# A change to a kernel

A Trainium2 kernel in raw Bass. Each change is traced through the code before it is run; then its result is given, and at the end why.

## The kernel

This version passes the check below. Parts that the changes do not touch are left out, as marked.

~~~python
import numpy as np
import concourse.bass as bass
from concourse import mybir
from contextlib import ExitStack
from itertools import zip_longest
P = 128
B, S, D = 4, 512, 128
NI = S // P
NT = B * NI
SC = 77
SK = SC + SC % 2
MASK_W = (SC + 3) // 4
G, HG, HR = 4, 4, 32
# ... lines 14 to 18 left out
NEG = -float(2 ** 100)
# ... lines 20 to 32 left out
for _n, _w in (("ident", P), ("causal", S // 2), ("cumul", P), ("cos", NI * 8), ("sin", NI * 8),
# ... lines 34 to 83 left out
        return ("free", self.earlier[tile]) if self.earlier[tile] else None
# ... lines 85 to 88 left out
    def made(self, name, *events):
        name = f"{self.engine}_{name}"
        self.latest = (name, self.table.step(name, 1, events))
        return self.table.sem(name), 1
# ... lines 93 to 108 left out
    def then_inc(self, *a):
        return self
# ... lines 111 to 115 left out
def interleaved(items):
    order, live = [], []
    for item in items + [[]]:
        live.append((item, 0))
        while live:
            now = [phases[n] for phases, n in reversed(live) if phases]
            for row in zip_longest(*(now[:1] + now[3:] + now[1:3])):
                for part in row:
                    order += part or []
# ... lines 125 to 128 left out
def beside(*phases):
    return [sum((part or [] for part in row), []) for row in zip_longest(*phases)]
# ... lines 131 to 145 left out
def cross_steps(n):
# ... lines 147 to 197 left out
                        [("apply", "g1", 0, b)], [("turn", "g1", 0, b)], [("gate", b)]]
        if u["proj"]:
            return s + [[("out_turn", "u", n, b)], [("out_project", "u", n, b)], [("unit_end", n, b)]]
        return s + [[("add_o", n, b), ("unit_end", n, b)]]
    def route(b):
        return in_rows((1, ("choose", b, 0)), (2, ("choose", b, 1)), (6, ("choose", b, 2)), (7, ("rank", b)),
                       (8, ("place", b)), *[(9 + i, ("scatter", b, i)) for i in range(NI)])
    def quantised(b):
        quantise = [("quantise", b, k) for k in range(3)]
        if b > 1:
            return [[[]]] * b + [
                in_rows((3, ("stats", "f2", 0, b)), (5, ("apply", "f2", 0, b)), *zip((7, 9, 11), quantise)),
                in_rows((1, ("turn", "f2", 0, b)), (3, ("f2_matmul", b)), (6, ("stats", "in", 0, b)), (10, ("apply", "in", 0, b)))]
        head = [[("stats", "f2", 0, b)], [("apply", "f2", 0, b)] + quantise]
        tail = [[], [], [("turn", "f2", 0, b)], [("f2_matmul", b)], [("stats", "in", 0, b)], [("apply", "in", 0, b)]]
        if b:
            return [head, tail]
        tail += [[("stats", "s", 0, b), ("variance", "s", 0, b)], [("apply", "s", 0, b)], [], [("turn", "s", 0, b)],
                 [("qkv", 0, b, 0)], [("qkv", 0, b, 1), ("bias_o", 0)]]
        return [head, tail, [[("rotate", 0, b, k)] for k in range(6)] + [[("cut_q", 0, b)], [("cut_k", 0, b)]]]
    if n == 3:
        items = [[prepare(b), scores(b), attend(b)] for b in range(B)]
        items[1][1] = beside(items[1][1], [[("clear", k)] for k in range(CLEARS)])
        for b, item in enumerate(items):
            more = quantised(b)
            item += [finish(b) + more[0]] + more[1:]
        return items
# ... lines 225 to 230 stand in the diff
    for row, step in placed:
        rows[row].append(step)
    return rows
def self_steps(l):
    def normalise(b):
        return in_rows((6, ("stats", "s", l, b)), (8, ("variance", "s", l, b)), (12, ("apply", "s", l, b)))
    def project_in(b):
        return in_rows((0, ("turn", "s", l, b)), (4, ("qkv", l, b, 0)), (8, ("qkv", l, b, 1)))
    def rotate(b, *rows):
        return in_rows(*[(row, ("rotate", l, b, k)) for k, row in rows])
    def prepare(b, g):
        if (l, b, g) == (0, 0, 0):
            return in_rows((11, ("qk_turn", l, b, g)))
        if (l, b) == (0, 0) and g < 3:
            return beside(in_rows((8, ("qk_turn", l, b, g))),
                          in_rows((0, ("stats", "s", l, 1)), (2, ("variance", "s", l, 1)), (4, ("apply", "s", l, 1)),
                                  (8, ("turn", "s", l, 1)), (10, ("qkv", l, 1, 0)), (12, ("qkv", l, 1, 1)))
                          if g == 1 else rotate(1, *[(k, 3 * k) for k in range(5)]))
        if b == 0 and l:
            return beside(in_rows((8, ("qk_turn", l, b, g))),
                          [in_rows((4, ("turn", "s", l, 1)), (10, ("qkv", l, 1, 0))),
                           [],
                           beside(in_rows((0, ("qkv", l, 1, 1))), rotate(1, (0, 2), (1, 4), (2, 7), (3, 10))),
                           beside(rotate(1, (4, 1), (5, 3)), in_rows((6, ("cut_q", l, 1))))][g])
        phase, c = in_rows((8, ("qk_turn", l, b, g))), b + 1
        if b and g == 0:
            phase = beside(in_rows((2, ("cut_k", l, b))), phase)
# ... lines 258 to 283 left out
    begin = in_rows((0, ("stats", "s", l, 0)), (0, ("variance", "s", l, 0)), (2, ("apply", "s", l, 0)), (4, ("turn", "s", l, 0)),
# ... lines 285 to 288 left out
    return begin, [turned], items
# ... lines 290 to 296 left out
def program_order():
# ... lines 298 to 315 left out
    for l in range(NL):
# ... lines 317 to 328 left out
        every += [item + last_experts(b) for b, item in enumerate(feed)] if l == NL - 1 else feed
# ... lines 330 to 358 left out
def build(nc, io):
    F32, BF, I32, FR = mybir.dt.float32, mybir.dt.bfloat16, mybir.dt.int32, mybir.dt.float32r
    U8, I8 = mybir.dt.uint8, mybir.dt.int8
    ALU, ACT, AX = mybir.AluOpType, mybir.ActivationFunctionType, mybir.AxisListType
    ORDER = program_order()
    with ExitStack() as ctx:
        T = Table(nc, ctx)
        def sb(name, shape, dt=F32):
            return ctx.enter_context(nc.sbuf_tensor(name, shape, dt))
# ... lines 368 to 375 left out
        down1 = A[:, 4096:6144].rearrange("p (e c d) -> p e c d", e=E8, c=2)
        k_tok = A[:, 0:2048].rearrange("p (t h r) -> p t h r", t=NI, h=16)
        y = A[:, 6144:8192].rearrange("p (t d) -> p t d", t=NT)
        v_self = bufs("v_self", 3, lambda n: (A[:, 1536 * n + 2048:1536 * n + 3584] if n < 2 else sb("v_third", [P, 1536])[:, :])
                      .rearrange("p (t c) -> p t c", t=NI))
        unit_w = bufs("unit_w", 2, lambda n: sb(f"unit_w{n}", [P, U_W]))
        att_w = bufs("att_w", 1, lambda n: sb("att_w", [P, L_ATT]))[0]
        ffn_w = bufs("ffn_w", 1, lambda n: sb("ffn_w", [P, L_FFN]))[0]
        x = sb("x", [P, NT, D])
        hT = sb("hT", [P, B, S])
        hn = bufs("hn", 2, lambda n: sb(f"hn{n}", [P, NI, D]))
        kx = sb("kx", [P, HG, G, B * SK], FR)
        vx = sb("vx", [P, B, 8 * VPAIR])
        q_g = bufs("q_g", 4, lambda n: sb(f"q_g{n}", [P, 2, S], FR))
        prob = bufs("prob", 6, lambda n: sb(f"prob{n}", [P, 2 * S]))
        oT = bufs("oT", 2, lambda n: sb(f"oT{n}", [P, S]))
        o_tok = bufs("o_tok", 2, lambda n: sb(f"o_tok{n}", [P, NI, D]))
        hid = bufs("hid", 2, lambda n: sb(f"hid{n}", [P, 4, S]))
        bias_q_raw = sb("bias_q", [P, NT * SK // 2])
        masked_q = bufs("masked_q", AHEAD, lambda n: sb(f"masked_q{n}", [P, 2, S], FR))
        masked_k = bufs("masked_k", 2, lambda n: sb(f"masked_k{n}", [P, 2, HG, SK], FR))
        alive = sb("alive", [P, NT])
        bias_q = bias_q_raw[:, :].bitcast(BF).rearrange("p (t k) -> p t k", t=NT)
        k_extra = bias_q_raw[:, 0:G * SK].rearrange("p (g k) -> p g k", g=G)
        qkv = sb("qkv", [P, NI, 3 * D])
        h1 = bufs("h1", 2, lambda n: qkv[:, :, D * n + D:D * n + 2 * D])
        normed = {"hn": hn, "h1": h1}
        blank = v_self[2][:, 0, 0:D]
# ... lines 404 to 409 stand in the diff
        mats = sb("mats", [P, MAT_W])
        ub = sb("ub", [P, 8, G])
        ubs = sb("ubs", [P, 8, G])
        ctxT = sb("ctxT", [P, B, SK])
        expert_b = sb("expert_b", [E8, D])
        wq8_words = sb("wq8", [P, D // 4], I32)
        wqb = sb("wqb", [P, D], BF)
        moments = bufs("moments", 3, lambda n: sb(f"moments{n}", [P, NI * 9]))
        rstd = bufs("rstd", 3, lambda n: sb(f"rstd{n}", [P, NI]))
        f2_hid = bufs("f2_hid", 2, lambda n: A[:, 5120 + S * n:5120 + S * n + S].rearrange("p (i d) -> p i d", i=NI))
        f2_scale = bufs("f2_scale", 2, lambda n: sb(f"f2_scale{n}", [P, 2 * NI]))
        f2_q = bufs("f2_q", 1, lambda n: bias_q_raw[:, G * SK:G * SK + S // 2].bitcast(BF))
        recip = sb("recip", [P, NI * 2 * HG])
        comb = sb("comb", [P, NT, E8])
        small = sb("small", [P, 16])
        mask_rows = {name: nc.dram_tensor(f"mask_{name}", (SC, B, S), F32) for name in MASK_AFTER}
        slots_in, slots_out = (nc.dram_tensor(name, (SLOTS + SPARE, D), F32) for name in ("slots_in", "slots_out"))
        maxima = [sb(f"maxima{n}", [P, NI, HG]) for n in range(2)]
        def ps(name, shape):
            return ctx.enter_context(nc.psum_tensor(name, shape, F32))
        flat = comb[:, :, :].rearrange("p t e -> p (t e)")
        share = flat[:, 0:2 * NT].rearrange("p (k t) -> p k t", k=2)
        slot = flat[:, 2 * NT:4 * NT].bitcast(I32).rearrange("p (k t) -> p k t", k=2)
        xT = bufs("xT", 3, lambda n: hT[:, :, :].rearrange("p b s -> p (b s)")[:, ES * n:ES * n + ES])
        ys = bufs("ys", 3, lambda n: A[:, 6144 + ES * n:6144 + ES * n + ES])
        wide = bufs("wide", 3, lambda n: ps(f"wide{n}", [P, 2 * S]))
        acc = bufs("acc", 2, lambda n: ps(f"acc{n}", [P, S]))
# ... lines 437 to 440 left out
        causal = const("causal").bitcast(BF)
# ... lines 442 to 467 left out
        hot_b = wk[:, 6 * W8:7 * W8].bitcast(BF).rearrange("p (k t e) -> p k t e", k=2, e=E8)
        base_b = wk[:, 7 * W8:7 * W8 + E8].bitcast(BF).rearrange("p (k e) -> p k e", k=2)
# ... lines 470 to 472 left out
        def moe_views(b):
# ... lines 474 to 476 left out
            return *four, k[:, 4 * W:4 * W + NI], k[0:E8, S:2 * S], k[:, S // 2:S].bitcast(BF)
# ... lines 478 to 502 left out
        def sync(e):
# ... lines 504 to 548 left out
            def f0_hidden(b, i):
                if (b, i) == (0, 0):
                    for w in need(("blank_rows",)):
                        e.wait_ge(*w)
                    e.dma_start(slots_in[0:SLOTS, :].rearrange("(p c) d -> p c d", p=P),
                                blank.unsqueeze(1).broadcast_to([P, SLOTS // P, D])).then_inc(
                        *landed("clear_slots", ("slots_blank",)))
                    e.dma_start(slots_out[SLOTS:SLOTS + SPARE, :].rearrange("(p c) d -> p c d", p=P),
                                blank.unsqueeze(1).broadcast_to([P, SPARE // P, D])).then_inc(*landed("clear_spare", ("slots_blank",)))
# ... lines 558 to 575 left out
            def fetch(n, b, g, hp):
# ... lines 577 to 581 left out
                if 2 * g + hp < AHEAD:
                    e.dma_start(to[HR:MASKED, :, :].bitcast(F32), mask_rows[name][:, b, :].unsqueeze(1).broadcast_to([SC, 2, S])).then_inc(
# ... lines 584 to 636 left out
        def tensor(e):
            m = Marks(T, "pe")
            need, made = m.need, m.made
            def mm(out, lhsT, rhs, start=True, stop=True, turn=False):
                return e.matmul(out, lhsT, rhs, start=start, stop=stop, is_transpose=turn)
# ... lines 642 to 644 left out
            def mask_turn(name):
                for b in range(B):
# ... lines 647 to 650 left out
                    for i in range(NI):
                        i_mm = mm(s[0:SC, P * i:P * i + P], bias_q[:, NI * b + i, 0:SC], ident_b[:, :])
                    i_mm.then_inc(*made("turn", tile))
            def turn(kind, k, b):
# ... lines 655 to 658 left out
                ends = [("free", held)] if kind != "g1" else []
# ... lines 660 to 663 left out
                i_mm.then_inc(*made("turn", tile, *ends))
# ... lines 665 to 673 left out
            def q_project(n, b):
# ... lines 675 to 681 left out
                ends = [("free", ("unit_w", n))] if n == 0 and b == B - 1 else []
                i_mm.then_inc(*made("project", tile, *ends))
# ... lines 684 to 703 left out
            def scores_max(n, b, g, half):
# ... lines 705 to 709 left out
                for tt in range(2):
                    t = 2 * half + tt
                    bank = s[:, S * tt:S * tt + HG * SK].rearrange("p (i k) -> p i k", i=HG)
                    if masked:
                        mm(bank, ident_b[:, :], bias_q[:, NI * b + t:NI * b + t + 1, :].broadcast_to([P, HG, SK]),
# ... lines 715 to 718 left out
                    i_mm = mm(bank, q[:, P * t:P * t + P], kx[:, :, g, SK * b:SK * b + SK], start=not masked)
                i_mm.then_inc(*made("scores", tile))
            def logits(n, b, g, hp):
# ... lines 722 to 726 left out
                for ii in range(2):
                    i = 2 * hp + ii
                    bank = s[0:SC, S * ii:S * ii + S]
                    if masked:
                        i_mm = mm(bank, masked_k[T.slot("masked_k", keys)][0:MASKED, g % 2, i, 0:SC],
                                  masked_q[T.slot("masked_q", held)][0:MASKED, ii, :])
                    else:
                        i_mm = mm(bank, kx[:, i, g, SK * b:SK * b + SC], q[:, :])
                ends = [("free", held)] if masked else []
                if hp and g % 2:
                    ends += [("free", ("q_g", n, b, g // 2))] + ([("free", keys)] if masked else [])
                i_mm.then_inc(*made("logits", tile, *ends))
            def values(n, b, g):
# ... lines 740 to 746 left out
                for i in range(HG):
                    p = prob[T.slot("prob", ("prob", n, b, g, i // 2))]
                    at0 = head_at(g, i)
                    i_mm = mm(a[HR * i:HR * i + HR, :], vx[0:SC, b, at0:at0 + HR], p[0:SC, S * (i % 2):S * (i % 2) + S],
                              start=g % 2 == 0, stop=g % 2 == 1)
                i_mm.then_inc(*made("values", ("values", n, b, g), ("free", ("prob", n, b, g, 0)),
                                    ("free", ("prob", n, b, g, 1)), *([tile] if g % 2 else [])))
# ... lines 754 to 769 left out
            def out_project(kind, k, b):
# ... lines 771 to 780 left out
                ends = [("free", ("unit_w" if kind == "u" else "att_w", k))] if b == B - 1 else []
                i_mm.then_inc(*made("out", tile, ("free", held), *ends))
# ... lines 783 to 823 left out
            def rank(b):
# ... lines 825 to 832 left out
                if b:
                    i_mm = mm(v, ones, base_b.unsqueeze(2).broadcast_to([P, 2, NI, E8]), start=False)
# ... lines 835 to 872 left out
                s, wt = wide[T.slot("wide", tile)], att_w
                for w in need(T.freed("wide", tile), ("att_w", l), ("turned", "s", l, b)):
                    e.wait_ge(*w)
                for tt in range(2):
                    i = 2 * half + tt
                    i_mm = mm(s[:, S * tt:S * tt + 3 * D], hT[:, b, P * i:P * i + P], wt[:, L_QKV:L_QKV + 3 * D])
                i_mm.then_inc(*made("project", tile))
            def bias_o(l):
                s = wide[T.slot("wide", ("bias_o", l))]
                for w in need(T.freed("wide", ("bias_o", l)), ("att_w", l)):
                    e.wait_ge(*w)
                mm(s[:, 0:P], vec[:, V_BV + l:V_BV + l + 1].broadcast_to([P, P]), att_w[:, L_WO:L_WO + P]).then_inc(
                    *made("project", ("bias_o", l)))
            def qk_turn(l, b, g):
                tile = ("sqk_turn", l, b, g)
                s = wide[T.slot("wide", tile)]
                for w in need(T.freed("wide", tile), ("sq_cut", l, b), ("sk_cut", l, b)):
                    e.wait_ge(*w)
                turn_queries(s[:, 0:S], cut_queries(("sqt", l, b)), g)
                turn_queries(s[:, S:2 * S], k_tok, g).then_inc(*made("q_turn", tile))
            def causal_max(l, b, g, k):
                tile = ("smax", l, b, g, k)
                s, qk = wide[T.slot("wide", tile)], q_g[T.slot("q_g", ("sq", l, b, g))]
                heads_in, blocks = CAUSAL_TILES[k]
                for w in need(T.freed("wide", tile), ("sqk_copied", l, b, g)):
                    e.wait_ge(*w)
                at0 = 0
                for t in blocks:
# ... lines 901 to 908 stand in the diff
                a = acc[T.slot("acc", tile)]
                for w in need(T.freed("acc", tile), ("smax_in", l, b, g)):
                    e.wait_ge(*w)
                turn_queries(a, cut_queries(("sqt", l, b)), g).then_inc(
                    *made("q_turn", tile, *([("free", ("sqt", l, b))] if g == G - 1 else [])))
            def self_logits(l, b, g, j, h0):
                tile = ("slogits", l, b, g, j, h0)
                s, qk = wide[T.slot("wide", tile)], q_g[T.slot("q_g", ("sq", l, b, g))]
                for w in need(T.freed("wide", tile), ("sq_filled", l, b, g)):
                    e.wait_ge(*w)
                for jj in (j,) if j < 2 else (2, 3):
                    for i in (h0, h0 + 1):
                        r, at0 = slice(HR * i, HR * i + HR), S * (i - h0) + (S // 2 if jj == 3 else 0)
                        i_mm = mm(s[:, at0:at0 + S - P * jj], qk[r, 1, P * jj:P * jj + P], qk[r, 0, P * jj:S])
                ends = [("free", ("sq", l, b, g))] if (j, h0) == (2, 2) else []
                i_mm.then_inc(*made("logits", tile, *ends))
            def self_values(l, b, g, j):
                tile = ("o", "s", l, b, g // 2)
                a, vs = acc[T.slot("acc", tile)], v_self[T.slot("v_self", ("vs", l, b))]
                first, last = (g % 2, j) == (0, 0), (g % 2, j) == (1, NI - 1)
                if first:
                    for w in need(T.freed("acc", tile), ("vs", l, b)):
                        e.wait_ge(*w)
                ends = []
                (_, pitch), at_key = self_tile(min(j, 2)), 2 * P if j == 3 else 0
                for i in range(HG):
                    pb = ("sprob", l, b, g, min(j, 2), i // 2 * 2)
                    if i % 2 == 0:
                        ends += [("free", pb)] if j != 2 else []
# ... lines 938 to 941 left out
                    at0 = head_at(g, i)
                    i_mm = mm(a[HR * i:HR * i + HR, P * j:S], vs[:, j, at0:at0 + HR], p, start=(g % 2, j) == (0, 0),
                              stop=last)
                if last:
                    ends += [tile] + ([("free", ("vs", l, b))] if g == G - 1 else [])
                i_mm.then_inc(*made("values", *ends))
# ... lines 948 to 954 left out
            def f3_down(l, b, i):
# ... lines 956 to 963 left out
                if i == NI - 1:
                    ends = [("free", ("ffn_w", l))] if b == B - 1 else []
                    i_mm.then_inc(*made("f3_down", tile, *[("free", held) for _, held in f3_hidden_tiles(l, b)], *ends))
# ... lines 967 to 983 left out
            def m_spread(b, pair):
# ... lines 985 to 988 left out
                for k in range(2):
                    x8 = 2 * pair + k
                    i_mm = mm(s[:, S * k:S * k + S], ident_b[:, x8:x8 + 1].broadcast_to([P, P]), hot_t)
# ... lines 992 to 1004 left out
                if pair == E8 // 2 - 1:
                    hot_t = moe_views(b)[5]
                    for w in need(("m_hot_t", b)):
                        e.wait_ge(*w)
                    for i in range(NI):
                        i_mm = mm(a[:, P * i:P * i + P], hot_t[:, P * i:P * i + P], expert_b[:, :], start=False, stop=i == NI - 1)
                    i_mm.then_inc(*made("moe", tile))
            do = dict(mask_turn=mask_turn, turn=turn, kv_project=kv_project, q_project=q_project, q_turn=q_turn,
                      q_full=q_full, max=scores_max, logits=logits, values=values, o_turn=o_turn, out_turn=out_turn,
                      out_project=out_project, f0_attn=f0_attn, f0_hidden=f0_hidden, f0_down=f0_down, f0_next=f0_next,
                      gate=gate, rank=rank, f1_turn=f1_turn, f1_hidden=f1_hidden, f1_down=f1_down, f2_matmul=f2_matmul,
                      qkv=qkv_project, bias_o=bias_o, qk_turn=qk_turn, causal_max=causal_max, self_full=self_full,
                      self_logits=self_logits, self_values=self_values, f3_hidden=f3_hidden, f3_down=f3_down,
                      m_route=m_route, m_turn=m_turn, m_spread=m_spread, m_experts=m_experts)
            for kind, *at in ORDER:
                if kind in do:
                    do[kind](*at)
                yield
        def vector(e):
            m = Marks(T, "dve")
            need, made, own = m.need, m.made, m.own
            def high_part(out, src):
                return e.tensor_scalar(out.bitcast(I32), src.bitcast(I32), HIGH, None, ALU.bitwise_and)
            for w in need(("blank",)):
                e.wait_ge(*w)
            for i in range(2):
                for g in range(G):
                    e.tensor_copy(kx[:, i, g, :], small[:, 0:1].broadcast_to([P, B * SK])).then_inc(*made("begin"))
            for w in need(("const",)):
                e.wait_ge(*w)
            e.tensor_copy(ident_b[:, :], ident).then_inc(*made("begin"))
            e.tensor_copy(cumul_b[:, 0:P], const("cumul")).then_inc(*made("begin"))
            e.memset(cumul_b[:, P:2 * P], 1.0).then_inc(*made("begin"))
            for w in need(("context",)):
                e.wait_ge(*w)
            for n in range(8):
                e.tensor_scalar(ubs[:, n, :], ub[:, n, :], const("kscale4" if n in (1, 2) else "kscale8"), None,
                                ALU.mult).then_inc(*made("begin", ("begun", "dve")))
            yield
            def find_alive(name):
                if name == "l0":
                    for w in need(own(), ("begun", "pool"), ("mask",)):
                        e.wait_ge(*w)
                    e.tensor_scalar(bias_q[:, :, 0:SC], mask_raw, 0.0, NEG, ALU.is_equal, ALU.mult).then_inc(
                        *made("mask", ("mask_q", "l0"), ("free", raw0)))
                after = {"l0": None, "l1": ("q_alive", 0, B - 1), "l3": ("q_alive", 2, B - 1)}[name]
                for w in need(own(), after):
                    e.wait_ge(*w)
                e.tensor_reduce(alive[:, :], bias_q[:, :, 0:SC], AX.X, ALU.max).then_inc(*made("mask"))
                for w in need(own()):
                    e.wait_ge(*w)
                e.tensor_scalar(alive[:, :], alive[:, :], 0.0, None, ALU.is_equal).then_inc(*made("mask", ("alive", name)))
            def stats(kind, k, b):
                if (kind, k, b) == ("u", 3, 0):
                    return variance(kind, k, b)
                stream, ready, _, _, _ = norm_of(kind, k, b)
                src = hn[T.slot("hn", ("hn", "f0", 0, b))] if stream == "h1" else tiles(streams[stream], b)
                mo = moments[T.slot("moments", ("moments", kind, k, b))]
                st = mo[:, 0:6 * NI].rearrange("p (i c) -> p i c", i=NI)
                for w in need(own(), ready):
                    e.wait_ge(*w)
                for i in range(NI):
# ... lines 1067 to 1075 left out
            def variance(kind, k, b):
# ... lines 1077 to 1088 left out
                if rms:
# ... lines 1090 to 1092 left out
                    e.scalar_tensor_tensor(out=ve, in0=ve, scalar=eps, in1=var, op0=ALU.add, op1=ALU.add).then_inc(
                        *made("stats", ("variance", kind, k, b)))
                else:
                    e.tensor_scalar(ve, var, eps, None, ALU.add).then_inc(*made("stats", ("variance", kind, k, b)))
            def apply(kind, k, b):
# ... lines 1098 to 1104 left out
                if held is None:
                    dst, free, ends = tiles(y, b), [("stored_slots", x8) for x8 in range(E8)], [("y", 0, b)]
                else:
                    dst, ends = normed[held[0]][T.slot(*held)], []
                    free = [T.freed(*held) if kind != "m1" else None]
                if kind == "f0" and k == 1:
                    ends = [("free", ("hn", "f0", 0, b))]
                for w in need(own(), ("rstd", kind, k, b), *free):
                    e.wait_ge(*w)
                for i in range(NI):
# ... lines 1115 to 1119 left out
                    i_op.then_inc(*made("apply", *((("applied", kind, k, b), *ends,
                                                    ("free", ("rstd", kind, k, b)),
                                                    ("free", ("moments", kind, k, b))) if i == NI - 1 else ())))
            def kv_project(n, b):
# ... lines 1124 to 1128 left out
                e.scalar_tensor_tensor(out=whole, in0=s[:, 0:G * SK].rearrange("p (g k) -> p g k", g=G),
                                       scalar=const("kscale4" if u["dh"] == 4 else "kscale8"),
                                       in1=ubs[:, n, :].unsqueeze(2).broadcast_to([P, G, SK]), op0=ALU.mult,
                                       op1=ALU.add).then_inc(*made("kv"))
# ... lines 1133 to 1137 left out
                e.tensor_tensor(heads_of(vx[0:SC, b, :])[:, :, :, 0:dh], pv, bv, ALU.add).then_inc(
                    *made("kv", ("free", ("kv_project", n, b))))
            def kv_cut(n, b):
# ... lines 1141 to 1143 left out
                if UNITS[n]["alibi"]:
                    e.tensor_tensor(whole, whole, k_extra, ALU.add).then_inc(*made("kv"))
# ... lines 1146 to 1151 left out
            def kv_spread(n, b, i0):
# ... lines 1153 to 1155 left out
                for i in (i0, i0 + 1):
                    r = slice(HR * i, HR * i + HR)
                    e.scalar_tensor_tensor(out=kx[r, i, :, SK * b:SK * b + SK], in0=high[r],
                                           scalar=const("pick")[r, 1:2], in1=whole[r], op0=ALU.mult,
                                           op1=ALU.add).then_inc(*made("kv", *([("kv", n, b)] if i == HG - 1 else [])))
            def q_project(n, b):
# ... lines 1162 to 1164 left out
                ends = [("free", ("unit_w", n))] if b == B - 1 else []
                e.tensor_tensor(qkv[:, :, 0:D], by_tile(s[:, 0:S]),
                                wt[:, U_BQ:U_BQ + D].unsqueeze(1).broadcast_to([P, NI, D]), ALU.add).then_inc(
                    *made("q", ("q_added", n, b), ("free", ("q_project", n, b)), *ends))
# ... lines 1169 to 1180 left out
            def fill_maxima(qt, g):
                v, top = qt[:, :, HG * g:HG * g + HG, :], maxima[g % 2][:, :, :]
                for w in need(own()):
                    e.wait_ge(*w)
                high_part(v[:, :, :, MROW], top).then_inc(*made("max_in"))
                for w in need(own()):
                    e.wait_ge(*w)
                return e.tensor_tensor(v[:, :, :, MROW + 1], top, v[:, :, :, MROW], ALU.subtract)
            def scores_max(n, b, g, half):
# ... lines 1190 to 1195 left out
                e.tensor_reduce(maxima[g % 2][:, 2 * half:2 * half + 2, :], v, AX.X, ALU.max, negate=True).then_inc(
# ... lines 1197 to 1199 left out
            def o_norm(kind, k, b, g):
# ... lines 1201 to 1211 left out
                e.tensor_tensor(out, v[:, :, :, 0:dh], rc.unsqueeze(3).broadcast_to([P, NI, 2 * HG, dh]),
                                ALU.mult).then_inc(*made("o", ("o_norm", kind, k, b, g), ("free", tile)))
            def out_project(kind, k, b):
# ... lines 1215 to 1222 left out
                e.tensor_tensor(dst, by_tile(s[:, 0:S]), dst, ALU.add).then_inc(
                    *made("out", ("free", ("out_project", kind, k, b)),
                          ("added", kind, k, b) if biased else (stream, v + 1, b)))
            def f0_attn(b):
                if b == 0:
                    for w in need(("small",)):
                        e.wait_ge(*w)
                    e.tensor_copy(wqb[:, :], wq8_words[:, :].bitcast(I8)).then_inc(*made("begin"))
# ... lines 1231 to 1233 left out
                e.scalar_tensor_tensor(out=hT[:, b, :], in0=s[:, 0:S], scalar=vec[:, V_ATTB:V_ATTB + 1],
                                       in1=t[:, 0:S], op0=ALU.add, op1=ALU.add).then_inc(
                    *made("f0", ("f0_hT", b), ("free", ("f0_attn", b)), ("free", ("f0_in", b))))
            def f0_down(b):
# ... lines 1238 to 1240 left out
                for i in range(NI):
                    x8 = (NI * b + i) % E8
                    e.tensor_scalar(y2[:, P * i:P * i + P], s[:, P * i:P * i + P], vec[:, V_B2 + x8:V_B2 + x8 + 1],
                                    None, ALU.add).then_inc(
                        *made("f0", *([("f0_biased", b), ("free", ("f0_down", b))] if i == NI - 1 else [])))
            def f0_next(b):
                s, y2 = wide[T.slot("wide", ("f0_next", b))], prob[T.slot("prob", ("f0_out", b))]
                nb = rows[:, R_NEXTB:R_NEXTB + P].unsqueeze(1).broadcast_to([P, NI, D])
                for w in need(own(), ("f0_next", b)):
                    e.wait_ge(*w)
                e.tensor_tensor(by_tile(y2[:, 0:S]), by_tile(s[:, 0:S]), nb, ALU.add).then_inc(
                    *made("f0", ("f0_ahead", b), ("free", ("f0_next", b))))
            def masks1():
# ... lines 1254 to 1256 left out
                for b in range(B):
                    e.tensor_tensor(bias_q[:, NI * b:NI * b + NI, 0:SC], am, pm[:, b:b + 1, :].broadcast_to([P, NI, SC]),
# ... lines 1259 to 1261 left out
                e.tensor_scalar(bias_q[:, :, 0:SC], bias_q[:, :, 0:SC], 0.0, NEG, ALU.is_gt, ALU.mult).then_inc(
                    *made("mask", ("mask_q", "l1"), ("free", ("raw", "l1"))))
                find_alive("l1")
            def exponents(lg, n, out, mx, name):
                for w in need(own()):
                    e.wait_ge(*w)
                e.tensor_reduce(mx, lg, AX.X, ALU.max).then_inc(*made(name))
                for w in need(own()):
                    e.wait_ge(*w)
                return e.tensor_tensor(out, lg, mx.unsqueeze(2).broadcast_to([P, n, E8]), ALU.subtract)
            def shares(n, out, mx, name):
                e.tensor_reduce(mx, out, AX.X, ALU.add).then_inc(*made(name))
# ... lines 1274 to 1278 left out
                e.tensor_tensor(out, out, mx.unsqueeze(2).broadcast_to([P, n, E8]), ALU.mult).then_inc(*made(name))
            def first_max(pv, n, mx, c, hot1, name, *ends):
                for w in need(own()):
                    e.wait_ge(*w)
                e.tensor_reduce(mx, pv, AX.X, ALU.max).then_inc(*made(name))
                for w in need(own()):
                    e.wait_ge(*w)
                e.tensor_tensor(c, pv, mx.unsqueeze(2).broadcast_to([P, n, E8]), ALU.is_equal).then_inc(*made(name))
                for w in need(own()):
                    e.wait_ge(*w)
                e.tensor_tensor(c, c, const("rev").unsqueeze(1).broadcast_to([P, n, E8]), ALU.mult).then_inc(*made(name))
                for w in need(own()):
                    e.wait_ge(*w)
                e.tensor_reduce(most[:, 0, 0:n], c, AX.X, ALU.max).then_inc(*made(name))
                for w in need(own()):
                    e.wait_ge(*w)
                e.tensor_tensor(hot1, c, most[:, 0, 0:n].unsqueeze(2).broadcast_to([P, n, E8]), ALU.is_equal).then_inc(
                    *made(name, *ends))
                for w in need(own()):
                    e.wait_ge(*w)
            def choose(b, k):
# ... lines 1300 to 1318 left out
                else:
                    first_max(probs, NI, tops[:, 1, :], cand, hot[:, 1], name)
                    e.tensor_copy(hot_b, hot).then_inc(*made(name, ("chosen", b)))
                    e.tensor_tensor(most[:, 0, :], tops[:, 0, :], tops[:, 1, :], ALU.add).then_inc(*made(name))
                    e.tensor_tensor(ranks, hot, const("place").rearrange("p (k e) -> p k e", k=2).unsqueeze(2)
                                    .broadcast_to([P, 2, NI, E8]), ALU.mult).then_inc(*made(name))
                    for w in need(own()):
                        e.wait_ge(*w)
                    e.tensor_scalar(most[:, 0, :], most[:, 0, :], 1e-9, None, ALU.add).then_inc(*made(name))
                    e.tensor_reduce(home, ranks, AX.X, ALU.add).then_inc(*made(name))
# ... lines 1329 to 1334 left out
                    e.tensor_tensor(tops, tops, most[:, 0, :].unsqueeze(1).broadcast_to([P, 2, NI]), ALU.mult).then_inc(
                        *made(name))
            def place(b):
                name, at = "place", slice(NI * b, NI * b + NI)
# ... lines 1339 to 1341 left out
                e.tensor_tensor(ranks, hot, v, ALU.mult).then_inc(*made(name, ("free", ("rank", b))))
                for w in need(own()):
                    e.wait_ge(*w)
                e.tensor_reduce(mine, ranks, AX.X, ALU.add).then_inc(*made(name))
                for w in need(own()):
                    e.wait_ge(*w)
                e.tensor_tensor(goal, mine, home, ALU.add).then_inc(*made(name))
# ... lines 1349 to 1354 left out
                e.tensor_tensor(slot[:, :, at], goal, const("spare").rearrange("p (k t) -> p k t", k=2)[:, :, at],
                                ALU.add).then_inc(*made(name, ("placed", b)))
                e.scalar_tensor_tensor(out=share[:, :, at], in0=mine, scalar=float(CAP) + 0.5, in1=tops, op0=ALU.is_lt,
                                       op1=ALU.mult).then_inc(*made(name))
                e.tensor_reduce(seen, hot[:, :, :, :].rearrange("p k t e -> p k e t"), AX.X, ALU.add).then_inc(*made(name))
# ... lines 1360 to 1363 left out
                else:
                    e.tensor_tensor(base_b, base_b, seen, ALU.add).then_inc(*made(name))
# ... lines 1366 to 1377 left out
            def f1_add(b, tile):
# ... lines 1379 to 1382 left out
                for k in range(2):
                    for w in need(own()):
                        e.wait_ge(*w)
                    for i in several:
                        t, at = NI * b + i, P * (NI * k + i)
                        e.scalar_tensor_tensor(out=x[:, t, :], in0=got[:, at:at + P], scalar=share[:, k, t:t + 1],
                                               in1=x[:, t, :], op0=ALU.mult, op1=ALU.add).then_inc(
# ... lines 1390 to 1392 left out
            def quantise(b, k):
                h, xs = hn[T.slot("hn", ("hn", "f2", 0, b))], f2_scale[T.slot("f2_scale", ("f2", b))]
                sc, inv = xs[:, 0:NI], xs[:, NI:2 * NI]
                if k == 0:
                    for w in need(own(), T.freed("f2_scale", ("f2", b))):
                        e.wait_ge(*w)
                    e.tensor_reduce(sc, h[:, :, :], AX.X, ALU.max, apply_absolute_value=True).then_inc(*made("f2"))
# ... lines 1400 to 1405 left out
                elif k == 1:
                    for w in need(own()):
                        e.wait_ge(*w)
                    for i in range(NI):
                        e.tensor_scalar(h[:, i, :], h[:, i, :], inv[:, i:i + 1], MAGIC, ALU.mult, ALU.add).then_inc(
                            *made("f2"))
                else:
                    for w in need(own()):
                        e.wait_ge(*w)
                    e.tensor_scalar(h[:, :, :], h[:, :, :], -MAGIC, -128.0, ALU.add, ALU.max).then_inc(*made("f2"))
# ... lines 1416 to 1418 left out
            def f2_matmul(b):
# ... lines 1420 to 1429 left out
                e.tensor_tensor(hv, hv, rows[:, R_QB:R_QB + P].unsqueeze(1).broadcast_to([P, NI, D]),
                                ALU.add).then_inc(*made("f2", ("f2_out", b)))
            def masks3(k):
                seg_i, seg, seg_lo, late = raw_masks3()
                iota = const("iota").unsqueeze(1).broadcast_to([P, NT, SC])
                bq = bias_q[:, :, 0:SC]
                if k == 0:
# ... lines 1437 to 1441 left out
                    e.tensor_scalar(seg_lo, seg, -float(LOOKBACK), None, ALU.add).then_inc(*made("mask"))
                    e.tensor_tensor(late, iota, seg.unsqueeze(2).broadcast_to([P, NT, SC]), ALU.is_gt).then_inc(
                        *made("mask"))
                elif k == 1:
                    for w in need(own(), ("values", 3, B - 1, G - 1), ("mask_cleared", "l3")):
                        e.wait_ge(*w)
                    e.tensor_tensor(bq, iota, seg_lo.unsqueeze(2).broadcast_to([P, NT, SC]), ALU.is_le).then_inc(
# ... lines 1449 to 1453 left out
                else:
                    for w in need(own()):
                        e.wait_ge(*w)
                    e.tensor_scalar(bq, late, NEG, None, ALU.mult).then_inc(
                        *made("mask", ("mask_q", "l3"), ("free", ("raw", "l3"))))
                    find_alive("l3")
            def qkv_project(l, b, half):
                s, wt = wide[T.slot("wide", ("qkv", l, b, half))], att_w
                v = s[:, :].rearrange("p (t c) -> p t c", t=2)
                bias = wt[:, L_BQKV:L_BQKV + 3 * D].unsqueeze(1).broadcast_to([P, 2, 3 * D])
                for w in need(own(), ("qkv", l, b, half), ("rotated", l, b - 1) if b else None):
                    e.wait_ge(*w)
                e.tensor_tensor(qkv[:, 2 * half:2 * half + 2, 0:2 * D], v[:, :, 0:2 * D], bias[:, :, 0:2 * D],
                                ALU.add).then_inc(*made("qkv", ("qkv_added", l, b, half)))
            def bias_o(l):
                row = att_w[:, L_BO:L_BO + P]
                for w in need(own(), ("bias_o", l)):
                    e.wait_ge(*w)
                e.tensor_tensor(row, wide[T.slot("wide", ("bias_o", l))][:, 0:P], row, ALU.add).then_inc(
                    *made("qkv", ("bias_added", l), ("free", ("bias_o", l))))
            def cut_q(l, b):
                qt, src = cut_queries(("sqt", l, b)), rot[:, :, 0:16, :]
                for w in need(own(), T.freed("hid", ("sqt", l, b)), ("rotated", l, b)):
                    e.wait_ge(*w)
                high_part(qt[:, :, :, 0:PART], src).then_inc(*made("cut", ("sq_top", l, b)))
            def cut_k(l, b):
                src = rot[:, :, 16:32, :]
                before = ("sqk_turn", l, b - 1, G - 1) if b else ("sqk_turn", l - 1, B - 1, G - 1) if l else ("cleared",)
                for w in need(own(), before):
                    e.wait_ge(*w)
                high_part(k_tok[:, :, :, 0:PART], src).then_inc(*made("cut", ("sk_top", l, b)))
            def causal_max(l, b, g, k):
# ... lines 1486 to 1501 stand in the diff
            def f3_hidden(l, b, c):
                s, h = wide[T.slot("wide", ("f3_hidden", l, b, c))], f3_hidden_part(l, b, c)
                for w in need(("f3_silu", l, b, c)):
                    e.wait_ge(*w)
                e.tensor_tensor(h, s[:, S:2 * S], h, ALU.mult).then_inc(
                    *made("f3_mul", ("f3_mul", l, b, c), ("free", ("f3_hidden", l, b, c))))
            def f3_add(l, b):
                dst = tiles(y, b)
                for w in need(own(), ("f3_down", l, b), ("y", 3 * l + 2, b)):
                    e.wait_ge(*w)
                e.tensor_tensor(dst, by_tile(acc[T.slot("acc", ("f3_down", l, b))][:, :]), dst, ALU.add).then_inc(
                    *made("f3_add", ("y", 3 * l + 3, b), ("free", ("f3_down", l, b))))
            def m_route(b):
                lg = moe_views(b)[0]
                for w in need(own(), ("m_route", b), T.freed("prob", ("route", b))):
                    e.wait_ge(*w)
                e.tensor_tensor(lg, acc[T.slot("acc", ("m_route", b))][:, 0:NI * E8].rearrange("p (i e) -> p i e", e=E8),
                                rows[:, R_RB:R_RB + E8].unsqueeze(1).broadcast_to([P, NI, E8]), ALU.add).then_inc(
                    *made("route", ("free", ("m_route", b))))
            def m_softmax(b):
                lg, pv, _, _, mx, _, _ = moe_views(b)
                exponents(lg, NI, pv, mx, "route").then_inc(*made("route", ("m_sub", b)))
                for w in need(("m_exp", b)):
                    e.wait_ge(*w)
                shares(NI, pv, mx, "route")
            def m_first(b):
                _, pv, c, hot1, mx, _, _ = moe_views(b)
                first_max(pv, NI, mx, c, hot1, "route", ("m_hot", b))
            def m_spread(b, pair):
# ... lines 1531 to 1534 left out
                e.tensor_tensor(own_tokens(b, pair), s[:, :].rearrange("p (k s) -> p k s", k=2),
                                hT[:, b, :].unsqueeze(1).broadcast_to([P, 2, S]), ALU.mult).then_inc(
                    *made("moe", ("m_own", b, pair), ("free", tile)))
            def m_sum(b):
# ... lines 1539 to 1541 left out
                for i in range(NI):
                    xt = x[:, NI * b + i, :]
                    e.scalar_tensor_tensor(out=xt, in0=a[:, P * i:P * i + P], scalar=mx[:, i:i + 1], in1=xt, op0=ALU.mult,
                                           op1=ALU.add).then_inc(
# ... lines 1546 to 1557 left out
        def scalar(e):
# ... lines 1559 to 1574 left out
            def turn(kind, k, b):
                tile, ends = ("turn", kind, k, b), []
# ... lines 1577 to 1591 left out
                else:
                    at0 = V_N1 + k if kind == "s" else V_N3 + k if kind == "f3" else V_N2 + k - 4 if k >= 4 else None
                    for w in need(tile, hT_before(kind, k, b)):
                        e.wait_ge(*w)
                    i_op = copy(hT[:, b, :], s) if at0 is None else e.activation(
                        hT[:, b, :], s, ACT.Copy, bias=0.0, scale=vec[:, at0:at0 + 1])
# ... lines 1598 to 1609 left out
            def qkv_project(l, b, half):
# ... lines 1611 to 1613 left out
                for tt in range(2):
                    at0 = S * tt + 2 * D
                    copy(heads_of(vs[:, 2 * half + tt, :])[:, :, :, 0:8],
                         s[:, at0:at0 + D].rearrange("p (c y r) -> p c y r", y=2, r=8)).then_inc(
# ... lines 1618 to 1731 left out
        def gpsimd(e):
            m = Marks(T, "pool")
            need, made, own, landed = m.need, m.made, m.own, m.landed
            e.memset(small[:, 0:1], 0.0).then_inc(*made("begin", ("blank",)))
            e.memset(blank, 0.0).then_inc(*made("begin", ("blank_rows",)))
            e.memset(vx[:, :, :], 0.0).then_inc(*made("begin"))
            for w in need(own()):
                e.wait_ge(*w)
            for b in range(B):
                e.memset(heads_of(vx[:, b, :])[:, :, :, VSUM], 1.0).then_inc(*made("begin"))
            for buf in o_tok:
                e.memset(buf[:, :, :], 0.0).then_inc(*made("begin"))
            e.memset(bias_q[:, :, :], 0.0).then_inc(*made("begin"))
            for i in range(2, HG):
                for g in range(G):
                    e.tensor_copy(kx[:, i, g, :], small[:, 0:1].broadcast_to([P, B * SK])).then_inc(
                        *made("begin", ("begun", "pool")))
# ... lines 1749 to 1760 left out
            def alive_(name):
                for held in masked_k:
                    e.tensor_copy(held[:, :, :, :].rearrange("p g i k -> p (g i) k"),
                                  const("ident")[:, HR:HR + SK].unsqueeze(1).broadcast_to([P, 2 * HG, SK])).then_inc(
                        *made("begin", ("masked_ones",)))
            def q_project(n, b):
# ... lines 1767 to 1772 left out
                e.tensor_tensor(v, v, alive[:, NI * b:NI * b + NI].unsqueeze(2).broadcast_to([P, NI, 16 * dh]),
                                ALU.mult).then_inc(*made("q", ("q_alive", n, b)))
            def q_cut(n, b):
# ... lines 1776 to 1782 left out
                if UNITS[n]["alibi"]:
# ... lines 1784 to 1786 left out
                    e.tensor_copy(qt[:, :, :, QROW], const("position").unsqueeze(2).broadcast_to([P, NI, 16])).then_inc(
                        *made("q", ("q_twin", n, b)))
            def bias_u(n, b):
# ... lines 1790 to 1794 left out
                e.tensor_tensor(dst, dst, bias.unsqueeze(1).broadcast_to([P, NI, D]), ALU.add).then_inc(
                    *made("out", ("biased", n, b), *([("free", ("unit_w", n))] if b == B - 1 else [])))
            def out_project(kind, k, b):
# ... lines 1798 to 1800 left out
                ends = [("free", ("att_w", k))] if b == B - 1 else []
                for w in need(own(), ("added", kind, k, b), ("bias_added", k)):
                    e.wait_ge(*w)
                e.tensor_tensor(dst, dst, bias.unsqueeze(1).broadcast_to([P, NI, D]), ALU.add).then_inc(
                    *made("out", ("y", 3 * k + 1, b), *ends))
            def add_o(n, b):
# ... lines 1807 to 1809 left out
                e.tensor_tensor(dst, dst, o_tok[T.slot("o_tok", held)][:, :, :], ALU.add).then_inc(
                    *made("out", ("x", UNITS[n]["v"] + 1, b), ("free", held)))
            def f0_next(b):
# ... lines 1813 to 1815 left out
                e.tensor_tensor(dst, dst, by_tile(y2[:, S:2 * S]), ALU.add).then_inc(
# ... lines 1817 to 1859 left out
            def f2_matmul(b):
# ... lines 1861 to 1863 left out
                e.tensor_tensor(dst, dst, f2_hid[T.slot("f2_hid", held)][:, :, :], ALU.add).then_inc(
# ... lines 1865 to 1870 left out
            def rotate(l, b, k):
# ... lines 1872 to 1874 left out
                if k < 2:
                    before = ("sk_cut", l, b - 1) if b else ("kv", 3 + l, B - 1)
                    to, other = slice(4 * k, 4 * k + 4), slice(4 - 4 * k, 8 - 4 * k)
                    for w in need(("qkv_added", l, b, 0), ("qkv_added", l, b, 1), before):
                        e.wait_ge(*w)
                    e.tensor_tensor(rot[:, :, :, to], qk[:, :, :, other],
                                    sn[:, :, to].unsqueeze(2).broadcast_to([P, NI, 32, 4]), ALU.mult).then_inc(*made("rope"))
                elif k < 4:
                    t = slice(2 * k - 4, 2 * k - 2)
                    for w in need(own()):
                        e.wait_ge(*w)
                    e.tensor_tensor(qk[:, t], qk[:, t], cs[:, t].unsqueeze(2).broadcast_to([P, 2, 32, 8]),
                                    ALU.mult).then_inc(*made("rope"))
                else:
                    t = slice(2 * k - 8, 2 * k - 6)
                    for w in need(own()):
                        e.wait_ge(*w)
                    e.tensor_tensor(rot[:, t], rot[:, t], qk[:, t], ALU.add).then_inc(
# ... lines 1893 to 1909 left out
            def self_logits(l, b, g, j, h0):
# ... lines 1911 to 1915 left out
                e.affine_select(out=v, in_=v, compare_op=ALU.is_ge, fill=0.0, base=0, pattern=[[0, many], [1, P]],
                                channel_multiplier=-1).then_inc(*made("causal", ("scaused", l, b, g, j, h0)))
# ... lines 1918 to 1921 left out
            def m_add(b):
# ... lines 1923 to 1925 left out
                e.tensor_tensor(h[:, :, :], h[:, :, :], rows[:, R_NF:R_NF + P].unsqueeze(1).broadcast_to([P, NI, D]),
# ... lines 1927 to 1929 left out
                e.tensor_tensor(dst, dst, h[:, :, :], ALU.add).then_inc(*made("out", ("x", 8, b)))
# ... lines 1931 to 1964 left out
def heads(w, dh):
    out = np.zeros((w.shape[0], 16, HR), w.dtype)
    for part in range(3):
        out[:, :, PART * part:PART * part + dh] = w.reshape(w.shape[0], 16, dh)[:, SLOT_HEAD]
# ... lines 1969 to 1971 left out
def constants():
# ... lines 1973 to 1978 left out
    late = np.concatenate([np.zeros((P, S - P)), np.where(r[None, :] > r[:, None], NEG, 0.0)], 1).astype(np.float32)
    put("causal", (late.view(np.uint32) >> 16).astype(np.uint16).view(np.float32))
# ... lines 1981 to 2012 left out
def layout(i):
# ... lines 2014 to 2035 left out
    for u in range(2):
        c = slice(64 * u, 64 * u + 64)
# ... lines 2038 to 2094 left out
~~~

## The check

Each version is built for the chip and then run in the instruction-level simulator with its race detector on. The run must end, and the outputs must be finite and agree with the reference within bounds. A version can fail by a data race, a semaphore race, a deadlock, NaN or inf, wrong values, a read of memory that it has not written, or a refusal by the build. The simulator fills memory that was never written with NaN and refuses most reads of bytes that still belong to an earlier tile.

## Change 1, to the kernel above

~~~diff
--- before.py
+++ after.py
@@ -225,6 +225,7 @@
     after = (lambda b: [route(b)]) if n == 2 else (lambda b: [])
     return [[prepare(b), scores(b), attend(b), finish(b)] + after(b) for b in range(B)]
 CAUSAL_TILES = [((0, 1), (1,)), ((2, 3), (1,)), ((0, 1), (2, 0)), ((2, 3), (2, 0)), ((0, 1), (3,)), ((2, 3), (3,))]
+UNMASKED = 2
 SELF_ROWS = 14
 def in_rows(*placed):
     rows = [[] for _ in range(SELF_ROWS)]
@@ -404,6 +405,7 @@
         rope_b = sb("rope_b", [P, NI * 2 * D])
         cst = sb("cst", [P, CONST_W])
         ident_b = sb("ident_b", [P, P], BF)
+        causal_b = sb("causal_b", [P, P], BF)
         cumul_b = sb("cumul_b", [P, 2 * P], BF)
         vec = sb("vec", [P, VEC_W])
         rows = sb("rows", [P, ROW_W])
@@ -901,8 +903,12 @@
                     for n, i in enumerate(heads_in):
                         r, at1 = slice(HR * i, HR * i + HR), S * n + at0
                         i_mm = mm(s[:, at1:at1 + P * t + P], qk[r, 0, P * t:P * t + P], qk[r, 1, 0:P * t + P],
-                                  start=t == blocks[0], stop=t == blocks[-1])
+                                  start=t == blocks[0], stop=k == UNMASKED and t == blocks[-1])
                     at0 += P * t + P
+                for c in range(2 if k != UNMASKED else 0):
+                    bank = s[:, S * c:S * c + S].rearrange("p (i k) -> p i k", i=NI)
+                    i_mm = mm(bank[:, blocks[0]:blocks[0] + len(blocks), :], ident_b[:, :],
+                              causal_b[:, :].unsqueeze(1).broadcast_to([P, len(blocks), P]), start=False)
                 i_mm.then_inc(*made("scores", tile))
             def self_full(l, b, g):
                 tile = ("sq_full", l, b, g)
@@ -1486,16 +1492,19 @@
                 tile, top = ("smax", l, b, g, k), maxima[g % 2]
                 s = wide[T.slot("wide", tile)]
                 heads_in, blocks = CAUSAL_TILES[k]
-                at0 = 0
+                h, at0 = slice(heads_in[0], heads_in[-1] + 1), 0
+                v = s[:, :].rearrange("p (i k) -> p i k", i=2)
                 for w in need(tile):
                     e.wait_ge(*w)
                 for t in blocks:
-                    n = P * t + P
-                    for c, i in enumerate(heads_in):
-                        part = s[:, S * c + at0:S * c + at0 + n]
-                        e.tensor_tensor_reduce(part, part, causal[:, S - n:S], 1.0, NEG, ALU.add, ALU.max,
-                                               top[:, t, i:i + 1]).then_inc(
-                            *made("max", *([("free", tile)] if (t, c) == (blocks[-1], 1) else [])))
+                    n, ends = P * t + P, [("free", tile)] if t == blocks[-1] else []
+                    if k == UNMASKED:
+                        for c, i in enumerate(heads_in):
+                            part = s[:, S * c + at0:S * c + at0 + n]
+                            e.tensor_tensor_reduce(part, part, causal[:, S - n:S], 1.0, NEG, ALU.add, ALU.max,
+                                                   top[:, t, i:i + 1]).then_inc(*made("max", *(ends if c == 1 else [])))
+                    else:
+                        e.tensor_reduce(top[:, t, h], v[:, :, at0:at0 + n], AX.X, ALU.max).then_inc(*made("max", *ends))
                     at0 += n
                 if k == len(CAUSAL_TILES) - 1:
                     fill_maxima(cut_queries(("sqt", l, b)), g).then_inc(*made("max_in", ("smax_in", l, b, g)))
~~~

### Trace

1. The diff, hunk by hunk.
   - Hunk 1 adds the module constant `UNMASKED = 2`, an index into `CAUSAL_TILES`.
   - Hunk 2 adds an SBUF tensor `causal_b`, `[P, P]` in BF, so 256 bytes per partition.
   - Hunk 3, in the tensor engine's `causal_max`, withholds `stop` from the score matmuls unless `k == UNMASKED`. It appends up to two matmuls per tile, with `ident_b` stationary and `causal_b` broadcast as the moving operand, into the two banks of a `wide` slot.
   - Hunk 4, in the vector engine's `causal_max`, keeps the masked `tensor_tensor_reduce` only for `k == 2`. Otherwise it takes the maximum with `tensor_reduce` over both banks at once. The `("free", tile)` event moves into `ends`.

2. Hunk 1: which tiles does `k` select? The list is 0: heads (0,1), blocks (1,); 1: (2,3), (1,); 2: (0,1), (2,0); 3: (2,3), (2,0); 4: (0,1), (3,); 5: (2,3), (3,). Only tile 2 keeps the mask on the vector engine, and both engines test the same constant, so no tile is masked twice or left out.

3. Hunk 3, columns. `bank` views 512 fp32 columns as 4 blocks of 128.
   - k = 0: t = 1 writes columns 0 to 255, and the diagonal key block is 128 to 255. `bank[:, 1:2, :]` is 128 to 255.
   - k = 3: t = 2 writes 0 to 383 with its diagonal at 256 to 383; then `at0` = 384 and t = 0 writes 384 to 511, which is all diagonal. `bank[:, 2:4, :]` is 256 to 511, two blocks.
   - k = 5: t = 3 writes 0 to 511 with its diagonal at 384 to 511. `bank[:, 3:4, :]` agrees.
   The right columns receive the addend in each case.

4. Hunk 3, accumulation. For k = 3, head n = 0 with t = 2 has `start=True` and clears the bits of bank 0, then sets columns 0 to 383. Head n = 1 does so in bank 1. At t = 0 `start` is False, and columns 384 to 511 have clear bits, so the matmul overwrites there. The mask matmul with `start=False` then finds set bits at 256 to 511 and adds. The Trainium skill's page on PSUM states this rule: without `first_mm`, add where the bit is set and overwrite where it is clear. Each output stays in one bank: c = 0 covers columns 0 to 511 of the slot and c = 1 covers 512 to 1023.

5. Hunk 3, operands. `ident_b` is BF `[P, P]`, and the moving operand is BF `[P, 1 or 2, 128]`, at most 256 columns, matching the output shape. The masked branch of `scores_max` likewise mixes a BF `ident_b` matmul with FR scores in one bank. Can the full-height mask matmul meet the preceding 32-row score matmul in the same bank as different row tiles? The mask matmul occupies all four row groups, including the one that the score matmul uses, and the skill page on TensorE says matmuls start and complete in program order. It names a hazard between distinct row tiles, while this pair shares a row group; the pages do not settle it for overlapping tiles, so it stays a small residual risk.

6. Hunk 2 and the new read: who writes `causal_b` before the first mask matmul? The vector engine's opening lines write `ident_b` with `e.tensor_copy(ident_b[:, :], ident)`, `cumul_b[:, 0:P]` with `const("cumul")`, and `cumul_b[:, P:2 * P]` with a memset. After the wait on `("context",)` come the `ubs` multiplies and then `yield`. Nothing there writes `causal_b`. The GpSimd opening writes `small`, `blank`, `vx`, `o_tok`, `bias_q` and part of `kx`.

7. Could an omitted line write it? The name is introduced by this diff, and lines omitted are untouched by it. Code from before the change could not have used a Python name that did not exist. The diff's only other mention of `causal_b` is the read `causal_b[:, :].unsqueeze(1).broadcast_to([P, len(blocks), P])`. `causal = const("causal").bitcast(BF)` is a view of the constants tensor, a different allocation made by its own `sb("cst", ...)` call. The suspicion therefore does not close: the 256 bytes have no writer under that name.

8. What follows from the read? On the first tile, (l, b, g, k) = (0, 0, 0, 0), both banks receive `ident_b.T @ causal_b` at columns 128 to 255. Unwritten memory holds NaN in the simulator, so, if the read itself is let through, even identity weights carry NaN into the scores. If the read is not itself reported, NaN reaches `fill_maxima` and the logits. Five of the six tiles per group take this path on any schedule.

9. Hunk 4, shapes and events. `v` is `[P, 2, 512]`; for k = 0 the reduce reads `[P, 2, 256]` into `top[:, 1, 0:2]`, and for k = 1 into `top[:, 1, 2:4]`. Its one PSUM tensor input is legal for the vector engine. For k = 3, t = 2 reduces columns 0 to 383 with no `ends`, and t = 0 reduces 384 to 511 and carries `("free", tile)`. For k = 2 the event sits at c = 1 of the last block, as before.

10. Hunk 4, waits. `for w in need(tile)` still precedes every read, and the tile's event hangs on the last `i_mm`, now the mask matmul of bank 1. Matmuls finish in order, so that event covers bank 0 too. The old lines also used no negation here, so the sign of the maximum is unchanged. Writes to `top` are followed by `need(own())` inside `fill_maxima`, before `top` is read.

11. Space: growth is 256 bytes per partition, and the total cannot be formed because several widths are in omitted lines.

12. Weighing. Columns, accumulation, shapes and events hold together. The operand `causal_b` is read by the first masked causal tile and has no writer, which is certain on every schedule. Having no writer, it involves no race. The expected first failure is a read of memory never written, with NaN as its visible consequence if the read itself is let through.

Verdict before the run: it reads memory that it has not written, or goes out of bounds (chance of passing: 3 in 100).

### Result

The version read memory that it had not written, or went out of bounds.

~~~text
RuntimeError: Attempt to read data for sbuf tensor causal_b (id: 45) accessed memory that's uninitialized
~~~

## Trying a fix

Steps 6 to 8 found it: the message's `causal_b` is the BF tensor of hunk 2, read by the mask matmul without any writer. The repair must fill its 128 columns with the diagonal block, `causal[:, S - P:S]`, beside the copy that fills `ident_b`.

~~~diff
--- before.py
+++ after.py
@@ -1040,4 +1040,5 @@
                 e.wait_ge(*w)
             e.tensor_copy(ident_b[:, :], ident).then_inc(*made("begin"))
+            e.tensor_copy(causal_b[:, :], causal[:, S - P:S]).then_inc(*made("begin"))
             e.tensor_copy(cumul_b[:, 0:P], const("cumul")).then_inc(*made("begin"))
             e.memset(cumul_b[:, P:2 * P], 1.0).then_inc(*made("begin"))
~~~

The copy follows the wait on `("const",)` and moves BF to BF, so -2^100 and the zeros stay exact, with query rows on partitions. It precedes the step that carries `("begun", "dve")`, adding one count to that semaphore and no bytes. The tensor engine likely waits for that event before it uses `ident_b`, which orders this read too. What remains is a hidden fault in the mixed accumulation or the bank-wide reduce. Chance of passing: 90 in 100.

The patched version passed the check.

The pass confirms that a writer for `causal_b` was all that was missing: the mask matmuls and the reduce over both banks passed with it. The patch cures the fault and gives up nothing of the change. The forecast guessed at a left-out line when it said that the tensor engine likely waits for `("begun", "dve")`; the pass shows the read ordered, not by which wait. The patched version was not run on a chip.

## Why change 1 failed

The rule that decides the case is the check's own: reading memory that was never written is a failure. Before the change these lines were safe because the vector engine took the mask straight from `causal`, a view of the loaded constants.

A chip would be harmed as well (not run): the matmul with `start=False` adds whatever the unwritten bytes hold, so the diagonal is not masked as intended and the maxima are taken over wrong scores.

The trace in hindsight. The forecast was right. Steps 6 and 7 decided it: the printed opening lines of the vector and GpSimd engines write other buffers, and left-out lines predate the new name. One attribution in step 5 is wrong: it credits the hazard between distinct row tiles to the page on TensorE, while the Trainium skill names it on its page on PSUM; nothing in the verdict rests on it. Recounted, the mask columns of step 3, the five of six tiles of step 8 and the 256 bytes of step 11 hold. Step 8 left open whether the read itself would be reported; it was, ahead of any NaN in an output. Step 5's doubt about a full-height matmul beside 32-row ones is not settled by the failure. The patched version keeps those matmuls, and its pass in the simulator does not settle that doubt for the chip. Step 11 could form no total because widths are left out; the patched version has the same buffer and was built.

To carry over. When a change adds an on-chip buffer and a reader for it, find the line that writes the bytes that are read, by the buffer's own name or through a view of it, and that is ordered before the first read; a separate allocation of similar name, here the constants behind `causal`, does not fill it.
